# A change to a kernel

A Trainium2 kernel in raw Bass. Each change is traced through the code before it is run; then its result is given, and at the end why.

## The inputs

From the reference program:

~~~python
kernel_name = 'mk_conv_preact_d1_conv_nhwc192_6e5b9d'
_drawn_inputs = setup_inputs
def setup_inputs(seed: int = 0):
    np.random.seed(seed)
    _w = jnp.asarray
    def _rec_inputs():
        import jax
        import jax.numpy as jnp
        _gk = jax.random.key(seed)
        x = -4.65e-05 + 0.9999 * jax.random.normal(jax.random.fold_in(_gk, 1), (4, 256, 256, 192), jnp.float32)
        return x
    x = _rec_inputs()
    def _L0_conv_setup():
        import jax, jax.numpy as jnp
        import numpy as np
        WS = 8
        DR = 2
        HD = 32
        NHEAD = 6
        C = 192
        SHIFT = WS // 2
        DP = WS // DR
        NQ = WS * WS
        NK = DP * DP
        def _rel_index():
            coords = np.array([[i, j] for i in range(WS) for j in range(WS)])
            idx = coords[:, None, :] - coords[None, :, :] + WS - 1
            idx = idx[:, :WS * WS // DR // DR, :]
            return idx
        def _shift_mask(nh, nw):
            p, r, s = (WS, DR, WS - SHIFT)
            m = np.zeros((nh, nw, p, p, p // r, p // r), dtype=bool)
            m[-1, :, :s, :, s // r:, :] = True
            m[-1, :, s:, :, :s // r, :] = True
            m[:, -1, :, :s, :, s // r:] = True
            m[:, -1, :, s:, :, :s // r] = True
            return m.reshape(1, 1, nh * nw, p * p, (p // r) ** 2)
        key = jax.random.key(seed)
        ks = jax.random.split(key, 10)
        d = {}
        d['x'] = jax.random.normal(ks[0], (4, 256, 256, C), dtype=jnp.float32)
        sc = C ** (-0.5)
        d['Wq'] = jax.random.normal(ks[1], (C, C), dtype=jnp.float32) * sc
        d['bq'] = jax.random.normal(ks[2], (C,), dtype=jnp.float32) * 0.01
        d['Wk'] = jax.random.normal(ks[3], (C, C), dtype=jnp.float32) * sc
        d['bk'] = jax.random.normal(ks[4], (C,), dtype=jnp.float32) * 0.01
        d['Wv'] = jax.random.normal(ks[5], (C, C), dtype=jnp.float32) * sc
        d['bv'] = jax.random.normal(ks[6], (C,), dtype=jnp.float32) * 0.01
        d['Wo'] = jax.random.normal(ks[7], (C, C), dtype=jnp.float32) * sc
        d['bo'] = jax.random.normal(ks[8], (C,), dtype=jnp.float32) * 0.01
        d['rel_table'] = jax.random.normal(ks[9], (NHEAD, 2 * WS - 1, 2 * WS - 1), dtype=jnp.float32) * 0.02
        return d
    _L0_conv_all = _L0_conv_setup()
    _L0_conv_in = {k: v for k, v in _L0_conv_all.items() if k in ('Wq', 'bq', 'Wk', 'bk', 'Wv', 'bv', 'Wo', 'bo', 'rel_table', )}
    del _L0_conv_all
    return {
        "x": x,
        "L0_conv_Wq": _L0_conv_in["Wq"],
        "L0_conv_bq": _L0_conv_in["bq"],
        "L0_conv_Wk": _L0_conv_in["Wk"],
        "L0_conv_bk": _L0_conv_in["bk"],
        "L0_conv_Wv": _L0_conv_in["Wv"],
        "L0_conv_bv": _L0_conv_in["bv"],
        "L0_conv_Wo": _L0_conv_in["Wo"],
        "L0_conv_bo": _L0_conv_in["bo"],
        "L0_conv_rel_table": _L0_conv_in["rel_table"],
    }
def setup_inputs(seed=0):
    import zlib
    import numpy as np
    out = dict(_drawn_inputs(seed))
    spreads = {}
    factors = {'L0_conv_bq': 54.664,
     'L0_conv_bk': 64.0,
     'L0_conv_bv': 7.232,
     'L0_conv_bo': 7.412,
     'L0_conv_rel_table': 8.0}
    for name, (base, spread) in spreads.items():
        noise = np.random.default_rng([zlib.crc32(name.encode()), seed]).standard_normal(out[name].shape)
        drawn = base * np.exp(spread * noise) if base else spread * noise
        out[name] = jnp.asarray(drawn.astype(out[name].dtype))
    for name, factor in factors.items():
        out[name] = (out[name] * factor).astype(out[name].dtype)
    return out
~~~

## The kernel

This version passes the check below. Parts that the changes do not touch are left out, as marked.

~~~python
import numpy as np
import concourse.bass as bass
from concourse import mybir
from contextlib import ExitStack
F32 = mybir.dt.float32
F16 = mybir.dt.float16
ALU = mybir.AluOpType
ACT = mybir.ActivationFunctionType
AX = mybir.AxisListType
B, H, W, C = 4, 256, 256, 192
WS, SHIFT = 8, 4
HEADS, HD = 6, 32
NQ, NK = WS * WS, (WS // 2) ** 2
GROUPS, GC = 32, 6
EPS = 1e-5
ROWS = H // WS
WB = 8
BLOCKS = W // WS // WB
TOK = WB * NQ
CA, CB = 128, C - 128
HA, HB = CA // HD, CB // HD
KEYS = WB * NK
# ... lines 23 to 29 stand in the diff
            return ctx.enter_context(nc.sbuf_tensor(name, shape, dt))
        def sem(name):
            return ctx.enter_context(nc.semaphore(name))
        x_in = [sb(f"x_in{j}", [128, 4, C]) for j in range(BLOCKS)]
# ... lines 34 to 52 stand in the diff
        mask_left = sb("mask_left", [128, 128], F16)
        mask_left_last = sb("mask_left_last", [128, 128], F16)
        bias32 = sb("bias32", [128, HEADS, NK])
# ... lines 56 to 68 left out
        pick = sb("pick", [128, 2, GROUPS])
        picked = sb("picked", [128, 4, GROUPS])
        norm = sb("norm", [128, 4])
        norm_b = sb("norm_b", [128, 2])
# ... lines 73 to 78 stand in the diff
        s_bias = sem("s_bias")
        s_x = [sem(f"s_x{j}") for j in range(BLOCKS)]
        s_o = [sem(f"s_o{j}") for j in range(BLOCKS)]
# ... lines 82 to 94 stand in the diff
            return 2 * (1 if j < BLOCKS - 1 else 2) * (4 if last_row else 1)
        def counted(j, b, rows, full=0):
            usual, last = dmas(j, False), dmas(j, True)
            return 16 * usual * (b * ROWS + rows) + 16 * (last - usual) * (b + full)
        def stat_source(b, i):
            return bass.AP(tensor=x.tensor, offset=(b * H * W + i * ST) * C, ap=[[H * W // 128 * C, 128], [1, ST * C]])
        def pieces(dram, tile, b, i, j, last_row):
# ... lines 102 to 109 left out
                                      tile[4 * cx + cy:4 * (cx + ncx) - 3 + (3 if step == 1 else cy):step,
                                           2 * dy:2 * dy + 2, :].rearrange("p a c -> p (a c)")))
            assert len(found) == dmas(j, last_row)
# ... lines 113 to 123 stand in the diff
                    sp.dma_start(near, far).then_inc(s_x[j], 16)
            def store(b, i, j, last_row):
                found = pieces(out, x_out[j], b, i, j, last_row)
                for far, near in found:
                    sp.dma_start(far, near).then_inc(s_o[j], 16)
            for k in range(2):
                sp.dma_start(stat_x[k][:].rearrange("p t c -> p (t c)"), stat_source(0, k)).then_inc(s_stat[k], 16)
            with sp.Fori(1, ROWS // 2) as i:
                for k in range(2):
                    sp.wait_ge(v_stat[k], i)
# ... lines 134 to 137 left out
            for half in range(2):
                for m in range(4):
                    for cx in range(4):
                        for n1 in range(2):
# ... lines 142 to 145 left out
                            sp.dma_start(bias32[p:p + 4, :, 8 * n1:8 * n1 + 8], far).then_inc(s_bias, 16)
            def rows(b, with_stats):
                if with_stats:
                    sp.wait_ge(v_stat[0], b * ROWS + ROWS // 2)
                    sp.dma_start(stat_x[0][:].rearrange("p t c -> p (t c)"), stat_source(b + 1, 0)).then_inc(s_stat[0], 16)
                with sp.Fori(0, ROWS - 2) as i:
                    for j in range(BLOCKS):
                        sp.wait_ge(v_added[j], 2 * (b * ROWS + i + 1))
                        store(b, i, j, False)
                        load(b, i + 1, j, False)
                    if with_stats:
                        sp.wait_ge(v_stat[0], b * ROWS + i + 1 + ROWS // 2)
# ... lines 158 to 160 left out
                for j in range(BLOCKS):
                    sp.wait_ge(v_added[j], 2 * (b * ROWS + i + 1))
                    store(b, i, j, False)
                    load(b, i + 1, j, True)
                if with_stats:
                    sp.wait_ge(v_stat[0], b * ROWS + i + 1 + ROWS // 2)
                    sp.dma_start(stat_x[0][:].rearrange("p t c -> p (t c)"),
                                 stat_source(b + 1, i + 1)).then_inc(s_stat[0], 16)
                for j in range(BLOCKS):
                    sp.wait_ge(v_added[j], 2 * (b * ROWS + ROWS))
# ... lines 171 to 176 left out
            for j in range(BLOCKS):
                sp.wait_ge(s_o[j], counted(j, B, 0))
        @block.gpsimd
        def _(pool):
            steps = [0]
            def done(ins):
                steps[0] += 1
                ins.then_inc(s_setup_p, 1)
                pool.wait_ge(s_setup_p, steps[0])
            def select(view, pattern, base, cm, op, fill):
                done(nc.gpsimd.affine_select(out=view, in_=view, compare_op=op, fill=fill, base=base,
                                             pattern=pattern, channel_multiplier=cm))
            done(nc.gpsimd.memset(ident[:], 0.0))
            select(ident[:], [[-1, 128]], 0, 1, ALU.not_equal, 1.0)
            done(nc.gpsimd.memset(head_mask[:], 1.0))
            select(head_mask[:], [[-HD, HEADS]], 0, 1, ALU.is_ge, 0.0)
            select(head_mask[:], [[HD, HEADS]], HD - 1, -1, ALU.is_ge, 0.0)
# ... lines 194 to 200 stand in the diff
                    v = v[:, 1:2, :]
                for off in (0, 64):
                    select(v, [[0, v.shape[1]], [-1, 64]], -off, 1, ALU.not_equal, fill)
# ... lines 204 to 215 stand in the diff
            def done(ins):
# ... lines 217 to 227 stand in the diff
                return last
            with dve.Fori(0, ROWS // 2) as i:
                for k in range(2):
# ... lines 231 to 242 left out
            cm = col_mask[:].rearrange("p h (x z) -> p h x z", x=2)
            done(nc.vector.tensor_scalar(rm[:, :, 0], rm[:, :, 0], top[:, 2:3], None, ALU.add))
# ... lines 245 to 250 stand in the diff
                done(nc.vector.tensor_copy(high, source))
                done(nc.vector.tensor_tensor(low, source, high, ALU.subtract))
            nc.vector.tensor_copy(bias16[64:128], bias16_low[64:128]).then_inc(s_setup, 1)
            def normalisation(b):
                count = [0]
                def link(ins):
                    count[0] += 1
                    ins.then_inc(v_chain, 1)
                    dve.wait_ge(v_chain, 11 * b + count[0])
                dve.wait_ge(v_stat[1], ROWS // 2)
                dve.wait_ge(v_stat[0], ROWS // 2 + b * ROWS)
                nc.vector.memset(norm_b[:], 0.0)
                for g in range(GROUPS):
                    last = nc.vector.bn_aggr(part[:, g, :], stats[:, g].rearrange("p r s -> p (r s)"))
                last.then_inc(v_part, 1)
                dve.wait_ge(v_part, b + 1)
                dve.wait_ge(p_mean, b + 1)
# ... lines 268 to 270 left out
                nc.vector.tensor_tensor(group_tmp[:], group_tmp[:], part[:, :, 1], ALU.add).then_inc(v_dev, 1)
                dve.wait_ge(p_var, b + 1)
                nc.vector.tensor_tensor(spread[:], ps[:, BV + 1, GROUPS:2 * GROUPS], half_eps[:], ALU.add).then_inc(v_var, 1)
# ... lines 274 to 278 left out
                nc.vector.tensor_tensor(norm_b[:], norm[:, 0:2], norm[:, 2:4], ALU.mult).then_inc(v_norm, 1)
            def pool_keys(n, j, arrived):
                dve.wait_ge(s_x[j], arrived)
                dve.wait_ge(v_pool, n)
                nc.vector.tensor_tensor(pool_dx[:], x_in[j][:, 0:4:2, :], x_in[j][:, 1:4:2, :], ALU.max).then_inc(v_pool1, 1)
# ... lines 284 to 313 stand in the diff
                dve.wait_ge(v_sum, n + 1)
                dve.wait_ge(v_probs, n)
                nc.vector.reciprocal(inverse[:], total[:]).then_inc(v_inv, 1)
                dve.wait_ge(v_inv, n + 1)
                nc.vector.tensor_tensor(flat, flat, inverse[:, :, None].to_broadcast(wide), ALU.mult).then_inc(v_probs, 1)
            def add_input(n, j, stored):
# ... lines 320 to 350 stand in the diff
            with dve.Fori(0, B - 1) as b:
                image(b, True)
# ... lines 353 to 426 stand in the diff
            with act.Fori(0, B) as b:
                image(b)
        @block.tensor
# ... lines 430 to 465 stand in the diff
                if rho is not None:
                    flat = row_mask[:].rearrange("p v h n -> p (v h n)")
                    for g in range(PAIRS):
                        mm(o[:, g, :], mask_left[:], flat[:, bass.ds(rho * HK, HK)], False, False)
                if j == BLOCKS - 1:
# ... lines 471 to 514 stand in the diff
                    n = (b * ROWS + i) * BLOCKS + j
                    more = not (last_row and j == BLOCKS - 1)
# ... lines 517 to 533 stand in the diff
                            score(n + 1, 1, nj)
                        elif nj:
                            score(n + 1, None, nj)
                        else:
                            score(n + 1, (i + 2) // ROWS, nj)
                    project_out(n)
# ... lines 540 to 558 stand in the diff
_INS = ["x", "Wq", "bq", "Wk", "bk", "Wv", "bv", "Wo", "bo"]
def kernel(**inputs):
# ... lines 561 to 572 left out
~~~

## The check

Each version is built for the chip and then run in the instruction-level simulator with its race detector on. The run must end, and the outputs must be finite and agree with the reference within bounds. A version can fail by a data race, a semaphore race, a deadlock, NaN or inf, wrong values, a read of memory that it has not written, or a refusal by the build. The simulator fills memory that was never written with NaN and refuses most reads of bytes that still belong to an earlier tile. The race detector takes semaphore waits and drains, with what follows from them, as order. Queue order serves between TensorE's matmuls and transposes, except in the row-tile case below; on another engine it does not order a compute instruction's write after an earlier compute instruction's read, whatever the distance. It also counts as data races, when nothing orders them, two engines on one PSUM bank and 32-partition quadrant, reads included; two matmuls from different row tiles of one tiling mode into one bank and quadrant; and two Pool instructions in which different Q7 cores both read or both write the same 16 partitions, the cores being counted from each operand's start partition. A wait on an engine's compute instruction covers its earlier compute instructions. Most reads of SBUF or PSUM bytes last written under another tensor's name are refused, padding included.

## Change 1, to the kernel above

~~~diff
--- before.py
+++ after.py
@@ -23,7 +23,10 @@
 HK = HEADS * NK
 PAIRS = WB // 2
 ST = H * W // 128 // ROWS
-BIG = 16384.0
+UP = 16.0
+SCALE = HD ** -0.5
+BIG = 32768.0
+SELECT_DVE = (3, 7)
 def attention_kernel(nc, x, wq, bq, wk, bk, wv, bv, wo, bo, flipped_table, out):
     with ExitStack() as ctx:
         def sb(name, shape, dt=F32):
@@ -34,19 +37,31 @@
         x_out = [sb(f"x_out{j}", [128, 4, C]) for j in range(BLOCKS)]
         pool_dx = sb("pool_dx", [128, 2, C])
         pooled = sb("pooled", [128, C])
-        xn_a, xn_b = sb("xn_a", [CA, TOK]), sb("xn_b", [CB + 1, TOK])
-        xd_a, xd_b = sb("xd_a", [CA, KEYS]), sb("xd_b", [CB + 1, KEYS])
-        q_a, q_b = sb("q_a", [CA, TOK]), sb("q_b", [CB, TOK])
-        kbd_a, kbd_b = sb("kbd_a", [CA, WB, HA, NK]), sb("kbd_b", [CB, WB, HB, NK])
-        vbt_a, vbt_b = sb("vbt_a", [CA, WB, HEADS, NK]), sb("vbt_b", [CB, WB, HEADS, NK])
-        vbd = sb("vbd", [HK, WB, C])
+        z_a, z_b = sb("z_a", [CA, TOK]), sb("z_b", [CB, TOK])
+        zd_a, zd_b = sb("zd_a", [CA, KEYS]), sb("zd_b", [CB, KEYS])
+        xh_a, xl_a, xs_b = (sb(n, [128, TOK], F16) for n in ("xh_a", "xl_a", "xs_b"))
+        dh_a, dl_a, ds_b = (sb(n, [128, KEYS], F16) for n in ("dh_a", "dl_a", "ds_b"))
+        qh_a, ql_a, qs_b = (sb(n, [128, TOK], F16) for n in ("qh_a", "ql_a", "qs_b"))
+        ks_a, ks_b = (sb(n, [128, 2, KEYS], F16) for n in ("ks_a", "ks_b"))
+        kbd_a = sb("kbd_a", [128, 2, WB, HA, NK], F16)
+        kbd_b = sb("kbd_b", [128, 2, WB, HB, NK], F16)
+        v16 = sb("v16", [KEYS, 2, C], F16)
+        vbd = sb("vbd", [HK, WB, 2, C], F16)
         scores = sb("scores", [128, PAIRS, HEADS, NK])
         top = sb("top", [128, PAIRS * HEADS])
         total = sb("total", [128, PAIRS * HEADS])
         inverse = sb("inverse", [128, PAIRS * HEADS])
-        probs_t = sb("probs_t", [HK, TOK])
-        at_a, at_b = sb("at_a", [CA, TOK]), sb("at_b", [CB + 1, TOK])
-        weights = {n: (sb(f"w{n}_a", [CA, C]), sb(f"w{n}_b", [CB + 1, C])) for n in "qkvo"}
+        ph, pl = (sb(n, [HK, TOK], F16) for n in ("ph", "pl"))
+        ah_a, al_a, as_b = (sb(n, [128, TOK], F16) for n in ("ah_a", "al_a", "as_b"))
+        w16 = {n: sb(f"w16_{n}", [128, 4, C + (CB if n == "k" else 0)], F16) for n in "qkvo"}
+        w32_a, w32_b = sb("w32_a", [128, C]), sb("w32_b", [128, C])
+        qk_bias = sb("qk_bias", [128, 4])
+        row_bias32 = sb("row_bias32", [1, 2, C])
+        row_bias = sb("row_bias", [128, 2, C], F16)
+        ones_rows = sb("ones_rows", [128, 2, 128], F16)
+        mask_a = sb("mask_a", [128, HA, NK], F16)
+        mask_b = sb("mask_b", [128, HB, NK], F16)
+        spread_w = sb("spread_w", [128, WB, 2 * 80 + 48], F16)
         ident = sb("ident", [128, 128])
         head_mask = sb("head_mask", [128, HEADS])
         two_ident = sb("two_ident", [128, 128], F16)
@@ -73,6 +88,7 @@
         ps = ctx.enter_context(nc.psum_tensor("ps", [128, 8, 512], F32))
         BX, BQ, BK, BS, BV = 0, 2, 4, 5, 6
         s_const = sem("s_const")
+        s_split = sem("s_split")
         s_setup = sem("s_setup")
         s_setup_p = sem("s_setup_p")
         s_setup_v = sem("s_setup_v")
@@ -82,13 +98,15 @@
         s_stat = [sem(f"s_stat{k}") for k in range(2)]
         v_stat = [sem(f"v_stat{k}") for k in range(2)]
         v_added = [sem(f"v_added{j}") for j in range(BLOCKS)]
-        (p_xt, p_kx, p_q, p_kv, p_s, p_vt, p_pt, p_av, p_wo, p_mean, p_var) = [
-            sem(n) for n in "p_xt p_kx p_q p_kv p_s p_vt p_pt p_av p_wo p_mean p_var".split()]
-        (a_xn, a_xd, a_q, a_vt, a_exp, a_pt, a_av) = [
-            sem(n) for n in "a_xn a_xd a_q a_vt a_exp a_pt a_av".split()]
-        (v_pool1, v_pool, v_kv, v_vt, v_max, v_sub, v_sum, v_inv, v_probs, v_part, v_dev, v_var, v_norm,
-         v_chain) = [sem(n) for n in ("v_pool1 v_pool v_kv v_vt v_max v_sub v_sum v_inv v_probs v_part "
-                                      "v_dev v_var v_norm v_chain").split()]
+        (p_kx, p_xt, p_kv, p_qa, p_q, p_s, p_sel, p_pt, p_av, p_wo, p_mean, p_var) = [
+            sem(n) for n in "p_kx p_xt p_kv p_qa p_q p_s p_sel p_pt p_av p_wo p_mean p_var".split()]
+        (a_zd, a_z, a_kv, a_qa, a_qb, a_sel, a_exp, a_pt, a_ava, a_avb) = [
+            sem(n) for n in "a_zd a_z a_kv a_qa a_qb a_sel a_exp a_pt a_ava a_avb".split()]
+        (v_pool1, v_pool, v_dh, v_xh, v_ks, v_kbd, v_v, v_q, v_sel, v_max, v_sub, v_sum, v_inv, v_probs, v_pt,
+         v_av, v_part, v_dev, v_var, v_norm, v_chain) = [
+            sem(n) for n in ("v_pool1 v_pool v_dh v_xh v_ks v_kbd v_v v_q v_sel v_max v_sub v_sum v_inv v_probs "
+                             "v_pt v_av v_part v_dev v_var v_norm v_chain").split()]
+        g_dl, g_xl = sem("g_dl"), sem("g_xl")
         g_rstd = sem("g_rstd")
         block = ctx.enter_context(nc.Block())
         def dmas(j, last_row):
@@ -113,11 +131,19 @@
             return found
         @block.sync
         def _(sp):
-            for n, w, bb in (("q", wq, bq), ("k", wk, bk), ("v", wv, bv), ("o", wo, bo)):
-                wa, wb = weights[n]
-                sp.dma_start(wa[:], w[0:CA, :]).then_inc(s_const, 16)
-                sp.dma_start(wb[0:CB, :], w[CA:C, :]).then_inc(s_const, 16)
-                sp.dma_start(wb[CB:CB + 1, :], bb.rearrange("(a c) -> a c", a=1)).then_inc(s_const, 16)
+            for k, w in enumerate((wq, wk, wv, wo)):
+                if k:
+                    sp.wait_ge(s_split, k)
+                sp.dma_start(w32_a[:], w[0:CA, :]).then_inc(s_const, 16)
+                for half in (0, CB):
+                    sp.dma_start(w32_b[half:half + CB, :], w[CA:C, :]).then_inc(s_const, 16)
+            for k, w in enumerate((bq, bk)):
+                column = w.rearrange("(c a) -> c a", a=1)
+                sp.dma_start(qk_bias[:, 2 * k:2 * k + 1], column[0:CA]).then_inc(s_const, 16)
+                for half in (0, CB):
+                    sp.dma_start(qk_bias[half:half + CB, 2 * k + 1:2 * k + 2], column[CA:C]).then_inc(s_const, 16)
+            for k, w in enumerate((bv, bo)):
+                sp.dma_start(row_bias32[:, k, :], w.rearrange("(a c) -> a c", a=1)).then_inc(s_const, 16)
             def load(b, i, j, last_row):
                 found = pieces(x, x_in[j], b, i, j, last_row)
                 for far, near in found:
@@ -194,7 +220,7 @@
             done(nc.gpsimd.memset(pick[:], 1.0))
             select(pick[:], [[CA, 2], [-GC, GROUPS]], 0, 1, ALU.is_ge, 0.0)
             select(pick[:], [[-CA, 2], [GC, GROUPS]], GC - 1, -1, ALU.is_ge, 0.0)
-            for t, fill in ((two_ident, 1.0), (mask_left, BIG), (mask_left_last, BIG)):
+            for t, fill in ((two_ident, UP * UP), (mask_left, BIG), (mask_left_last, BIG)):
                 done(nc.gpsimd.memset(t[:], 0.0))
                 v = t[:].rearrange("p (a q) -> p a q", a=2)
                 if t is mask_left_last:
@@ -204,12 +230,27 @@
             for t, kv, bit in ((row_mask[:, 1], "y", 1), (col_mask[:], "x", 0)):
                 done(nc.gpsimd.memset(t, 0.0))
             done(nc.gpsimd.memset(row_mask[:, 0], 0.0))
+            done(nc.gpsimd.memset(spread_w[:], 0.0))
+            select(spread_w[:, :, 80:96], [[-NK, WB], [-1, NK]], 0, 1, ALU.not_equal, 1.0)
+            done(nc.gpsimd.memset(ones_rows[:], 0.0))
+            for k, one in enumerate((1.0, UP)):
+                for r in (0, 32):
+                    done(nc.gpsimd.memset(ones_rows[r:r + 1, k, :], one))
             done(nc.gpsimd.memset(averager[:], 1.0 / 128))
             done(nc.gpsimd.memset(power[:], -0.5))
             nc.gpsimd.memset(half_eps[:], EPS).then_inc(s_setup, 1)
+            def low_parts(n):
+                pool.wait_ge(v_dh, n + 1)
+                nc.gpsimd.tensor_tensor(dl_a[:], zd_a[:], dh_a[:], ALU.subtract)
+                nc.gpsimd.tensor_tensor(ds_b[CB:128, :], zd_b[:], ds_b[0:CB, :], ALU.subtract).then_inc(g_dl, 1)
+                pool.wait_ge(v_xh, n + 1)
+                nc.gpsimd.tensor_tensor(xl_a[:], z_a[:], xh_a[:], ALU.subtract)
+                nc.gpsimd.tensor_tensor(xs_b[CB:128, :], z_b[:], xs_b[0:CB, :], ALU.subtract).then_inc(g_xl, 1)
             with pool.Fori(0, B) as b:
                 pool.wait_ge(v_var, b + 1)
                 nc.gpsimd.tensor_tensor(group_mv[:, 1, :], spread[:], power[:], ALU.pow).then_inc(g_rstd, 1)
+                with pool.Fori(0, ROWS * BLOCKS) as n:
+                    low_parts(b * (ROWS * BLOCKS) + n)
         @block.vector
         def _(dve):
             steps = [0]
@@ -217,11 +258,27 @@
                 steps[0] += 1
                 ins.then_inc(s_setup_v, 1)
                 dve.wait_ge(s_setup_v, steps[0])
-            done(nc.vector.memset(xn_b[CB:CB + 1, :], 1.0))
-            done(nc.vector.memset(xd_b[CB:CB + 1, :], 1.0))
-            done(nc.vector.memset(at_b[CB:CB + 1, :], 1.0))
-            done(nc.vector.memset(vbt_a[:], 0.0))
-            done(nc.vector.memset(vbt_b[:], 0.0))
+            for t in (*w16.values(), row_bias, ks_b):
+                done(nc.vector.memset(t[:], 0.0))
+            for k, n in enumerate("qkvo"):
+                t = w16[n]
+                dve.wait_ge(s_const, 16 * 3 * (k + 1))
+                for w in (w32_a, w32_b):
+                    done(nc.vector.tensor_scalar(w[:], w[:], UP, None, ALU.mult))
+                rest = slice(0, CB) if n != "o" else slice(CB, 128)
+                for slot, w, rows in ((0, w32_a, slice(0, 128)), (2, w32_b, slice(0, 128))):
+                    done(nc.vector.tensor_copy(t[:, slot, 0:C], w[:]))
+                    rows = rows if slot == 0 else rest
+                    done(nc.vector.tensor_tensor(t[rows, slot + 1, 0:C], w[rows, :], t[rows, slot, 0:C], ALU.subtract))
+                if n == "k":
+                    done(nc.vector.tensor_copy(t[:, :, C:C + CB], t[:, :, CA:C]))
+                nc.vector.memset(top[:, 0:1], 0.0).then_inc(s_split, 1)
+                dve.wait_ge(s_split, k + 1)
+            dve.wait_ge(s_const, 16 * 20)
+            done(nc.vector.tensor_scalar(qk_bias[:], qk_bias[:], UP, None, ALU.mult))
+            done(nc.vector.tensor_scalar(row_bias32[:], row_bias32[:], UP, None, ALU.mult))
+            done(nc.vector.tensor_copy(row_bias[0:1], row_bias32[:]))
+            done(nc.vector.tensor_tensor(row_bias[32:33], row_bias32[:], row_bias[0:1], ALU.subtract))
             def take_in(k, row, groups):
                 for g in groups:
                     last = nc.vector.bn_stats(stats[:, g, row, :], stat_x[k][:, :, GC * g:GC * g + GC])
@@ -245,6 +302,10 @@
             done(nc.vector.tensor_scalar(rm[:, :, 1], rm[:, :, 1], top[:, 4:5], None, ALU.add))
             done(nc.vector.tensor_scalar(cm[:, :, 0], cm[:, :, 0], top[:, 3:4], None, ALU.add))
             done(nc.vector.tensor_scalar(cm[:, :, 1], cm[:, :, 1], top[:, 5:6], None, ALU.add))
+            done(nc.vector.tensor_copy(mask_a[:], head_mask[:, 0:HA, None].to_broadcast([128, HA, NK])))
+            done(nc.vector.tensor_tensor(mask_b[:], head_mask[:, 0:HB, None].to_broadcast([128, HB, NK]),
+                                         head_mask[:, HB:2 * HB, None].to_broadcast([128, HB, NK]), ALU.add))
+            done(nc.vector.tensor_scalar(bias32[:], bias32[:], 1.0 / SCALE, None, ALU.mult))
             for h in range(HEADS):
                 source = bias32[:, h].rearrange("p (y x) -> p x y", x=4)
                 high, low = (t[:, h].rearrange("p (x y) -> p x y", x=4) for t in (bias16, bias16_low))
@@ -284,30 +345,71 @@
                 dve.wait_ge(v_pool1, n + 1)
                 dve.wait_ge(p_kx, n)
                 nc.vector.tensor_tensor(pooled[:], pool_dx[:, 0], pool_dx[:, 1], ALU.max).then_inc(v_pool, 1)
+            def high_parts(n):
+                dve.wait_ge(a_zd, n + 1)
+                dve.wait_ge(p_kv, n)
+                nc.vector.tensor_copy(dh_a[:], zd_a[:])
+                nc.vector.tensor_copy(ds_b[0:CB, :], zd_b[:]).then_inc(v_dh, 1)
+                dve.wait_ge(a_z, n + 1)
+                dve.wait_ge(p_q, n)
+                nc.vector.tensor_copy(xh_a[:], z_a[:])
+                nc.vector.tensor_copy(xs_b[0:CB, :], z_b[:]).then_inc(v_xh, 1)
             def keys_values(n):
-                dve.wait_ge(p_kv, n + 1)
+                dve.wait_ge(a_kv, n + 1)
+                dve.wait_ge(v_kbd, n)
+                nc.vector.scalar_tensor_tensor(ks_a[:, 1, :], ps[:, BK, 0:KEYS], qk_bias[:, 2:3], ks_a[:, 0, :],
+                                               ALU.add, ALU.subtract)
+                nc.vector.scalar_tensor_tensor(ks_b[0:CB, 1, :], ps[0:CB, BK, KEYS:2 * KEYS], qk_bias[0:CB, 3:4],
+                                               ks_b[0:CB, 0, :], ALU.add, ALU.subtract).then_inc(v_ks, 1)
+                nc.vector.tensor_tensor(v16[:, 1, :], ps[:, BK, 2 * KEYS:2 * KEYS + C], v16[:, 0, :],
+                                        ALU.subtract).then_inc(v_v, 1)
+                dve.wait_ge(v_ks, n + 1)
                 dve.wait_ge(p_s, n)
-                dve.wait_ge(p_vt, 4 * n)
-                for k, (t, rows, heads, h0) in enumerate(((kbd_a, CA, HA, 0), (kbd_b, CB, HB, 0),
-                                                          (vbt_a, CA, HA, 0), (vbt_b, CB, HB, HA))):
-                    source = ps[0:rows, BK, KEYS * k:KEYS * k + KEYS].rearrange("p (w n) -> p w n", n=NK)
+                for t, source, mask, heads in ((kbd_a, ks_a, mask_a, HA), (kbd_b, ks_b, mask_b, HB)):
+                    wide = [128, 2 * WB, heads, NK]
                     last = nc.vector.tensor_tensor(
-                        t[:, :, h0:h0 + heads, :],
-                        source[:, :, None, :].to_broadcast([rows, WB, heads, NK]),
-                        head_mask[0:rows, None, 0:heads, None].to_broadcast([rows, WB, heads, NK]), ALU.mult)
-                    if k == 1:
-                        last.then_inc(v_kv, 1)
-                last.then_inc(v_vt, 1)
-            def softmax(n):
-                flat = scores[:].rearrange("p g h n -> p (g h) n")
+                        t[:].rearrange("p s w h n -> p (s w) h n"),
+                        source[:].rearrange("p s (w n) -> p (s w) n", n=NK)[:, :, None, :].to_broadcast(wide),
+                        mask[:, None, :, :].to_broadcast(wide), ALU.mult)
+                last.then_inc(v_kbd, 1)
+            def queries(n):
+                dve.wait_ge(a_qa, n + 1)
+                nc.vector.scalar_tensor_tensor(ql_a[:], ps[:, BQ, :], qk_bias[:, 0:1], qh_a[:], ALU.add, ALU.subtract)
+                for half in range(2):
+                    cols = slice(TOK // 2 * half, TOK // 2 * (half + 1))
+                    dve.wait_ge(a_qb, 2 * n + half + 1)
+                    last = nc.vector.scalar_tensor_tensor(
+                        qs_b[CB:128, cols], ps[CB * half:CB * half + CB, BQ + 1, 0:TOK // 2],
+                        qk_bias[CB * half:CB * half + CB, 1:2], qs_b[0:CB, cols], ALU.add, ALU.subtract)
+                last.then_inc(v_q, 1)
+            def spread_values(n):
+                dve.wait_ge(p_av, n)
+                for w in SELECT_DVE:
+                    dve.wait_ge(p_sel, WB * n + w + 1)
+                    nc.vector.tensor_copy(vbd[:, w].rearrange("p s c -> p (s c)"),
+                                          ps[0:HK, BV + w % 2, 0:2 * C]).then_inc(v_sel, 1)
+            def probs_low(n):
+                dve.wait_ge(a_pt, n + 1)
+                dve.wait_ge(p_av, n)
+                nc.vector.tensor_tensor(pl[:], ps[0:HK, BS, :], ph[:], ALU.subtract).then_inc(v_pt, 1)
+            def attended_low(n):
+                dve.wait_ge(p_wo, n)
+                dve.wait_ge(a_ava, n + 1)
+                nc.vector.tensor_tensor(al_a[:], ps[:, BX, :], ah_a[:], ALU.subtract)
+                dve.wait_ge(a_avb, n + 1)
+                nc.vector.tensor_tensor(as_b[0:CB, :], ps[CB:128, BX + 1, :], as_b[CB:128, :],
+                                        ALU.subtract).then_inc(v_av, 1)
+            flat = scores[:].rearrange("p g h n -> p (g h) n")
+            wide = [128, PAIRS * HEADS, NK]
+            def softmax_head(n):
                 source = ps[:, BS, 0:PAIRS * HK].rearrange("p (a n) -> p a n", n=NK)
-                wide = [128, PAIRS * HEADS, NK]
                 dve.wait_ge(p_s, n + 1)
                 dve.wait_ge(v_sub, n)
                 nc.vector.tensor_reduce(top[:], source, AX.X, ALU.max).then_inc(v_max, 1)
                 dve.wait_ge(v_max, n + 1)
                 dve.wait_ge(p_pt, n)
                 nc.vector.tensor_tensor(flat, source, top[:, :, None].to_broadcast(wide), ALU.subtract).then_inc(v_sub, 1)
+            def softmax_tail(n):
                 dve.wait_ge(a_exp, n + 1)
                 dve.wait_ge(v_inv, n)
                 nc.vector.tensor_reduce(total[:], flat, AX.X, ALU.add).then_inc(v_sum, 1)
@@ -320,31 +422,45 @@
                 dve.wait_ge(p_wo, n + 1)
                 dve.wait_ge(s_o[j], stored)
                 for k in range(2):
-                    nc.vector.tensor_tensor(x_out[j][:, 2 * k:2 * k + 2, :],
-                                            ps[:, BQ + k, 0:2 * C].rearrange("p (m c) -> p m c", m=2),
-                                            x_in[j][:, 2 * k:2 * k + 2, :], ALU.add).then_inc(v_added[j], 1)
+                    nc.vector.scalar_tensor_tensor(x_out[j][:, 2 * k:2 * k + 2, :],
+                                                   ps[:, BQ + k, 0:2 * C].rearrange("p (m c) -> p m c", m=2),
+                                                   1.0 / (UP * UP), x_in[j][:, 2 * k:2 * k + 2, :],
+                                                   ALU.mult, ALU.add).then_inc(v_added[j], 1)
             def row(b, i, with_stats, last_row):
                 for j in range(BLOCKS):
                     n = (b * ROWS + i) * BLOCKS + j
-                    softmax(n)
-                    if not (last_row and j == BLOCKS - 1):
-                        keys_values(n + 1)
-                    add_input(n, j, counted(j, b, i))
+                    more = not (last_row and j == BLOCKS - 1)
+                    softmax_tail(n)
+                    if more:
+                        high_parts(n + 1)
+                    probs_low(n)
+                    spread_values(n)
                     if j < BLOCKS - 2:
                         pool_keys(n + 2, j + 2, counted(j + 2, b, i + 1, int(last_row)))
                     elif not last_row:
                         pool_keys(n + 2, j - 2, counted(j - 2, b, i + 2, (i + 2) // ROWS))
+                    if more:
+                        keys_values(n + 1)
+                        queries(n + 1)
+                    attended_low(n)
                     if with_stats:
                         if j == 0:
                             dve.wait_ge(s_stat[0], 16 * (ROWS // 2 + b * ROWS + i + 1))
                         last = take_in(0, i, range(8 * j, 8 * j + 8))
                         if j == BLOCKS - 1:
                             last.then_inc(v_stat[0], 1)
+                    if more:
+                        softmax_head(n + 1)
+                    add_input(n, j, counted(j, b, i))
             def image(b, with_stats):
                 normalisation(b)
                 for j in range(2):
                     pool_keys(b * ROWS * BLOCKS + j, j, counted(j, b, 1))
-                keys_values(b * ROWS * BLOCKS)
+                n = b * ROWS * BLOCKS
+                high_parts(n)
+                keys_values(n)
+                queries(n)
+                softmax_head(n)
                 with dve.Fori(0, ROWS - 1) as i:
                     row(b, i, with_stats, False)
                 row(b, ROWS - 1, with_stats, True)
@@ -353,74 +469,80 @@
             image(B - 1, False)
         @block.scalar
         def _(act):
-            def split(t, order):
-                if order == "cells":
-                    return t.rearrange("p (w m c) -> p m w c", w=WB, m=4)
-                return t.rearrange("p (m w c) -> p w m c", w=WB, m=4)
             def norm_x(n):
                 act.wait_ge(p_xt, n + 1)
-                act.wait_ge(p_q, n)
-                nc.scalar.activation(xn_a[:], ps[:, BX, :], ACT.Identity, bias=norm_b[:, 0:1], scale=norm[:, 0:1])
-                nc.scalar.activation(xn_b[0:CB, :], ps[0:CB, BX + 1, :], ACT.Identity,
-                                     bias=norm_b[0:CB, 1:2], scale=norm[0:CB, 1:2]).then_inc(a_xn, 1)
+                act.wait_ge(v_xh, n)
+                act.wait_ge(g_xl, n)
+                nc.scalar.activation(z_a[:], ps[:, BX, :], ACT.Identity, bias=norm_b[:, 0:1], scale=norm[:, 0:1])
+                nc.scalar.activation(z_b[:], ps[0:CB, BX + 1, :], ACT.Identity,
+                                     bias=norm_b[0:CB, 1:2], scale=norm[0:CB, 1:2]).then_inc(a_z, 1)
             def norm_keys(n):
                 act.wait_ge(p_kx, n + 1)
-                act.wait_ge(p_kv, n)
-                nc.scalar.activation(xd_a[:],
-                                     ps[:, BK, 0:KEYS], ACT.Identity,
-                                     bias=norm_b[:, 0:1], scale=norm[:, 0:1])
-                nc.scalar.activation(xd_b[0:CB, :],
-                                     ps[0:CB, BK, KEYS:2 * KEYS],
-                                     ACT.Identity, bias=norm_b[0:CB, 1:2], scale=norm[0:CB, 1:2]).then_inc(a_xd, 1)
+                act.wait_ge(v_dh, n)
+                act.wait_ge(g_dl, n)
+                nc.scalar.activation(zd_a[:], ps[:, BK, 0:KEYS], ACT.Identity, bias=norm_b[:, 0:1], scale=norm[:, 0:1])
+                nc.scalar.activation(zd_b[:], ps[0:CB, BK, KEYS:2 * KEYS], ACT.Identity,
+                                     bias=norm_b[0:CB, 1:2], scale=norm[0:CB, 1:2]).then_inc(a_zd, 1)
+            def keys_values(n):
+                act.wait_ge(p_kv, n + 1)
+                act.wait_ge(v_kbd, n)
+                act.wait_ge(p_sel, WB * n)
+                nc.scalar.activation(ks_a[:, 0, :], ps[:, BK, 0:KEYS], ACT.Identity, bias=qk_bias[:, 2:3])
+                nc.scalar.activation(ks_b[:, 0, :], ps[:, BK, KEYS:2 * KEYS], ACT.Identity, bias=qk_bias[:, 3:4])
+                nc.scalar.activation(v16[:, 0, :], ps[:, BK, 2 * KEYS:2 * KEYS + C], ACT.Copy).then_inc(a_kv, 1)
             def queries(n):
+                act.wait_ge(p_qa, n + 1)
+                act.wait_ge(p_s, n)
+                nc.scalar.activation(qh_a[:], ps[:, BQ, :], ACT.Identity, bias=qk_bias[:, 0:1]).then_inc(a_qa, 1)
                 act.wait_ge(p_q, n + 1)
-                act.wait_ge(p_s, n)
-                nc.scalar.activation(split(q_a[:], "cells"), ps[:, BQ, :].rearrange("p (m w c) -> p m w c", w=WB, m=4),
-                                     ACT.Copy, scale=HD ** -0.5)
-                nc.scalar.activation(split(q_b[:], "cells"),
-                                     ps[0:CB, BQ + 1, :].rearrange("p (m w c) -> p m w c", w=WB, m=4),
-                                     ACT.Copy, scale=HD ** -0.5).then_inc(a_q, 1)
+                for half in range(2):
+                    nc.scalar.activation(qs_b[0:CB, TOK // 2 * half:TOK // 2 * (half + 1)],
+                                         ps[CB * half:CB * half + CB, BQ + 1, 0:TOK // 2],
+                                         ACT.Identity, bias=qk_bias[CB * half:CB * half + CB, 1:2]).then_inc(a_qb, 1)
             def values(n):
                 act.wait_ge(p_av, n)
-                for k in range(4):
-                    act.wait_ge(p_vt, 4 * n + k + 1)
-                    nc.scalar.activation(vbd[:, 2 * k:2 * k + 2, :].rearrange("p w c -> p (w c)"),
-                                         ps[0:HK, BV + k % 2, 0:2 * C], ACT.Copy).then_inc(a_vt, 1)
+                for w in range(WB):
+                    if w not in SELECT_DVE:
+                        act.wait_ge(p_sel, WB * n + w + 1)
+                        nc.scalar.activation(vbd[:, w].rearrange("p s c -> p (s c)"),
+                                             ps[0:HK, BV + w % 2, 0:2 * C], ACT.Copy).then_inc(a_sel, 1)
             def exps(n):
                 act.wait_ge(v_sub, n + 1)
                 nc.scalar.activation(scores[:].rearrange("p g h n -> p (g h n)"),
-                                     scores[:].rearrange("p g h n -> p (g h n)"), ACT.Exp).then_inc(a_exp, 1)
+                                     scores[:].rearrange("p g h n -> p (g h n)"), ACT.Exp,
+                                     scale=SCALE / (UP * UP)).then_inc(a_exp, 1)
             def probs(n):
                 act.wait_ge(p_pt, n + 1)
                 act.wait_ge(p_av, n)
-                nc.scalar.activation(probs_t[:], ps[0:HK, BV, :], ACT.Copy).then_inc(a_pt, 1)
+                nc.scalar.activation(ph[:], ps[0:HK, BS, :], ACT.Copy).then_inc(a_pt, 1)
             def attended(n):
                 act.wait_ge(p_av, n + 1)
                 act.wait_ge(p_wo, n)
-                nc.scalar.activation(split(at_a[:], "windows"), ps[:, BX, :].rearrange("p (w m c) -> p w m c", w=WB, m=4),
-                                     ACT.Copy)
-                nc.scalar.activation(split(at_b[0:CB, :], "windows"),
-                                     ps[0:CB, BX + 1, :].rearrange("p (w m c) -> p w m c", w=WB, m=4),
-                                     ACT.Copy).then_inc(a_av, 1)
+                nc.scalar.activation(ah_a[:], ps[:, BX, :], ACT.Copy).then_inc(a_ava, 1)
+                nc.scalar.activation(as_b[CB:128, :], ps[CB:128, BX + 1, :], ACT.Copy).then_inc(a_avb, 1)
             def row(b, i, last_row):
                 for j in range(BLOCKS):
                     n = (b * ROWS + i) * BLOCKS + j
                     more = not (last_row and j == BLOCKS - 1)
-                    exps(n)
-                    values(n)
                     if more:
                         norm_keys(n + 1)
                         norm_x(n + 1)
                     probs(n)
-                    if more:
+                    values(n)
+                    if more:
+                        keys_values(n + 1)
                         queries(n + 1)
                     attended(n)
+                    if more:
+                        exps(n + 1)
             def image(b):
                 n = b * ROWS * BLOCKS
                 act.wait_ge(v_norm, b + 1)
                 norm_keys(n)
                 norm_x(n)
+                keys_values(n)
                 queries(n)
+                exps(n)
                 with act.Fori(0, ROWS - 1) as i:
                     row(b, i, False)
                 row(b, ROWS - 1, True)
@@ -430,36 +552,47 @@
         def _(pe):
             def mm(o, left, right, start, stop):
                 return nc.tensor.matmul(o, left, right, start=start, stop=stop, skip_group_check=True)
+            def tokens(t, w):
+                return t.rearrange("p (m w c) -> p m w c", w=WB, c=NK)[:, :, w, :]
             def transposes(n, j, arrived):
                 pe.wait_ge(s_x[j], arrived)
                 pe.wait_ge(v_pool, n + 1)
-                pe.wait_ge(v_vt, n)
+                pe.wait_ge(v_v, n)
                 nc.tensor.transpose(ps[0:CA, BK, 0:KEYS], pooled[:, 0:CA], ident[:])
                 nc.tensor.transpose(ps[0:CB, BK, KEYS:2 * KEYS], pooled[:, CA:C], ident[:]).then_inc(p_kx, 1)
                 for m in range(4):
-                    nc.tensor.transpose(ps[0:CA, BX, 128 * m:128 * m + 128], x_in[j][:, m, 0:CA], ident[:])
-                    last = nc.tensor.transpose(ps[0:CB, BX + 1, 128 * m:128 * m + 128], x_in[j][:, m, CA:C], ident[:])
+                    columns = [ps[0:rows, BX + k, :].rearrange("p (w m c) -> p w m c", w=WB, c=NK)[:, :, m, :]
+                               for k, rows in enumerate((CA, CB))]
+                    nc.tensor.transpose(columns[0], x_in[j][:, m, 0:CA], ident[:])
+                    last = nc.tensor.transpose(columns[1], x_in[j][:, m, CA:C], ident[:])
                 last.then_inc(p_xt, 1)
-            def project(n):
-                pe.wait_ge(a_xd, n + 1)
-                for k, w in enumerate("kv"):
-                    wa, wb = weights[w]
-                    for chunk, (lo, hi) in enumerate(((0, CA), (CA, C))):
-                        o = ps[0:hi - lo, BK, (2 * k + chunk) * KEYS:(2 * k + chunk + 1) * KEYS]
-                        mm(o, wa[:, lo:hi], xd_a[:], True, False)
-                        last = mm(o, wb[:, lo:hi], xd_b[:], False, True)
-                last.then_inc(p_kv, 1)
-                pe.wait_ge(a_xn, n + 1)
-                wa, wb = weights["q"]
-                for chunk, (lo, hi) in enumerate(((0, CA), (CA, C))):
-                    o = ps[0:hi - lo, BQ + chunk, :]
-                    mm(o, wa[:, lo:hi], xn_a[:], True, False)
-                    last = mm(o, wb[:, lo:hi], xn_b[:], False, True)
+            def products(o, pairs):
+                for k, (left, right) in enumerate(pairs):
+                    last = mm(o, left, right, k == 0, k == len(pairs) - 1)
+                return last
+            def project_keys(n):
+                pe.wait_ge(v_dh, n + 1)
+                pe.wait_ge(g_dl, n + 1)
+                operand = [(0, dh_a), (1, dh_a), (0, dl_a), (2, ds_b), (3, ds_b)]
+                for lo in (0, CA):
+                    products(ps[:, BK, lo:lo + KEYS], [(w16["k"][:, s, lo:lo + 128], t[:]) for s, t in operand])
+                products(ps[:, BK, 2 * KEYS:2 * KEYS + C], [(ones_rows[:, 0, :], row_bias[:, 0, :])] +
+                         [(t[:], w16["v"][:, s, :]) for s, t in operand]).then_inc(p_kv, 1)
+            def project_queries(n):
+                pe.wait_ge(v_xh, n + 1)
+                pe.wait_ge(g_xl, n + 1)
+                operand = [(0, xh_a), (1, xh_a), (2, xs_b), (3, xs_b), (0, xl_a)]
+                products(ps[:, BQ, :], [(w16["q"][:, s, 0:CA], t[:]) for s, t in operand]).then_inc(p_qa, 1)
+                for k, (s, t) in enumerate(operand):
+                    for half in range(2):
+                        last = mm(ps[CB * half:CB * half + CB, BQ + 1, 0:TOK // 2], w16["q"][:, s, CA:C],
+                                  t[:, TOK // 2 * half:TOK // 2 * (half + 1)], k == 0, k == len(operand) - 1)
                 last.then_inc(p_q, 1)
             def score(n, rho, j):
                 pe.wait_ge(v_sub, n)
-                pe.wait_ge(a_q, n + 1)
-                pe.wait_ge(v_kv, n + 1)
+                pe.wait_ge(v_pt, n)
+                pe.wait_ge(v_q, n + 1)
+                pe.wait_ge(v_kbd, n + 1)
                 o = ps[:, BS, 0:PAIRS * HK].rearrange("p (g k) -> p g k", g=PAIRS)
                 mm(o, two_ident[:], bias16[:].rearrange("p h n -> p (h n)")[:, None, :].to_broadcast([128, PAIRS, HK]),
                    True, False)
@@ -471,44 +604,58 @@
                     mm(o[:, PAIRS - 1, :], mask_left_last[:], col_mask[:].rearrange("p h n -> p (h n)"), False, False)
                 for w in range(WB):
                     p = 64 * (w % 2)
-                    mm(o[p:p + 64, w // 2, 0:HA * NK], q_a[:, NQ * w:NQ * w + NQ],
-                       kbd_a[:, w].rearrange("p h n -> p (h n)"), False, False)
-                    last = mm(o[p:p + 64, w // 2, HA * NK:HK], q_b[:, NQ * w:NQ * w + NQ],
-                              kbd_b[:, w].rearrange("p h n -> p (h n)"), False, w >= WB - 2)
+                    cols = slice(NQ * w, NQ * w + NQ)
+                    k_high, k_low = (kbd_a[:, s, w].rearrange("p h n -> p (h n)") for s in range(2))
+                    for left, right in ((qh_a, k_high), (qh_a, k_low), (ql_a, k_high)):
+                        mm(o[p:p + 64, w // 2, 0:HA * NK], left[:, cols], right, False, False)
+                    for s in range(2):
+                        last = mm(o[p:p + 64, w // 2, HA * NK:HK], qs_b[:, cols],
+                                  kbd_b[:, s, w].rearrange("p h n -> p (h n)"), False, s == 1 and w >= WB - 2)
                 last.then_inc(p_s, 1)
+            def selected(n, w):
+                if w in SELECT_DVE:
+                    pe.wait_ge(v_sel, len(SELECT_DVE) * n + SELECT_DVE.index(w) + 1)
+                else:
+                    mine = [k for k in range(WB) if k not in SELECT_DVE]
+                    pe.wait_ge(a_sel, len(mine) * n + mine.index(w) + 1)
             def values(n):
-                pe.wait_ge(v_vt, n + 1)
-                pe.wait_ge(a_pt, n)
-                for k in range(4):
-                    pe.wait_ge(a_vt, 4 * n + k - 1) if k else pe.wait_ge(a_vt, 4 * n)
-                    for w in (0, 1):
-                        nc.tensor.transpose(ps[0:HK, BV + k % 2, C * w:C * w + CA],
-                                            vbt_a[:, 2 * k + w].rearrange("p h n -> p (h n)"), ident[:])
-                        last = nc.tensor.transpose(ps[0:HK, BV + k % 2, C * w + CA:C * w + C],
-                                                   vbt_b[:, 2 * k + w].rearrange("p h n -> p (h n)"), ident[0:CB, 0:CB])
-                    last.then_inc(p_vt, 1)
+                pe.wait_ge(v_v, n + 1)
+                for w in range(WB):
+                    if w < 2:
+                        pe.wait_ge(a_sel, (WB - len(SELECT_DVE)) * n)
+                        pe.wait_ge(v_sel, len(SELECT_DVE) * n)
+                    else:
+                        selected(n, w - 2)
+                    o = ps[:, BV + w % 2, 0:2 * C].rearrange("p (s c) -> p s c", s=2)
+                    for h in range(HEADS):
+                        at = 80 - NK * h
+                        last = mm(o[:, :, HD * h:HD * h + HD], spread_w[:, w, at:at + 128],
+                                  v16[:, :, HD * h:HD * h + HD], True, True)
+                    last.then_inc(p_sel, 1)
             def probs(n):
                 pe.wait_ge(v_probs, n + 1)
-                pe.wait_ge(a_vt, 4 * n + 3)
                 for g in range(PAIRS):
-                    last = nc.tensor.transpose(ps[0:HK, BV, 128 * g:128 * g + 128],
+                    last = nc.tensor.transpose(ps[0:HK, BS, 128 * g:128 * g + 128],
                                                scores[:, g].rearrange("p h n -> p (h n)"), ident[:])
                 last.then_inc(p_pt, 1)
             def attend(n):
-                pe.wait_ge(a_pt, n + 1)
-                pe.wait_ge(a_vt, 4 * n + 4)
+                pe.wait_ge(v_pt, n + 1)
+                selected(n, WB - 2)
+                selected(n, WB - 1)
                 for w in range(WB):
-                    mm(ps[0:CA, BX, NQ * w:NQ * w + NQ], vbd[:, w, 0:CA], probs_t[:, NQ * w:NQ * w + NQ], True, True)
-                    last = mm(ps[0:CB, BX + 1, NQ * w:NQ * w + NQ], vbd[:, w, CA:C],
-                              probs_t[:, NQ * w:NQ * w + NQ], True, True)
+                    cols = slice(NQ * w, NQ * w + NQ)
+                    for bank, c in ((BX, 0), (BX + 1, C - 128)):
+                        last = products(tokens(ps[:, bank, :], w), [(vbd[:, w, s, c:c + 128], t[:, cols])
+                                                            for s, t in ((0, ph), (0, pl), (1, ph))])
                 last.then_inc(p_av, 1)
             def project_out(n):
-                pe.wait_ge(a_av, n + 1)
-                wa, wb = weights["o"]
+                pe.wait_ge(v_av, n + 1)
                 for m in range(4):
-                    o = ps[:, BQ + m // 2, C * (m % 2):C * (m % 2) + C]
-                    mm(o, at_a[:, 128 * m:128 * m + 128], wa[:], True, False)
-                    last = mm(o, at_b[:, 128 * m:128 * m + 128], wb[:], False, True)
+                    cols = slice(128 * m, 128 * m + 128)
+                    last = products(ps[:, BQ + m // 2, C * (m % 2):C * (m % 2) + C],
+                                    [(ones_rows[:, 1, :], row_bias[:, 1, :])] +
+                                    [(t[:, cols], w16["o"][:, s, :])
+                                     for s, t in ((0, ah_a), (1, ah_a), (0, al_a), (2, as_b), (3, as_b))])
                 last.then_inc(p_wo, 1)
             def row(b, i, last_row):
                 for j in range(BLOCKS):
@@ -517,17 +664,19 @@
                     nj = (j + 1) % BLOCKS
                     arrived = (counted(nj, b, i + 1, int(last_row)) if nj else
                                counted(nj, b, i + 2, (i + 2) // ROWS))
-                    values(n)
-                    if more:
-                        pe.wait_ge(a_av, n)
+                    if more:
+                        pe.wait_ge(v_av, n)
                         transposes(n + 1, nj, arrived)
                     probs(n)
-                    if more:
+                    values(n)
+                    if more:
+                        project_keys(n + 1)
                         if j:
                             pe.wait_ge(v_added[j - 1], 2 * (b * ROWS + i + 1))
                         else:
                             pe.wait_ge(v_added[BLOCKS - 1], 2 * (b * ROWS + i))
-                        project(n + 1)
+                        project_queries(n + 1)
+                        pe.wait_ge(a_z, n + 2)
                     attend(n)
                     if more:
                         if last_row:
@@ -540,19 +689,19 @@
             def image(b):
                 n = b * ROWS * BLOCKS
                 pe.wait_ge(v_part, b + 1)
-                pe.wait_ge(a_vt, 4 * n)
+                pe.wait_ge(v_sel, len(SELECT_DVE) * n)
                 mm(ps[:, BV + 1, 0:GROUPS], averager[:], part[:, :, 0], True, True).then_inc(p_mean, 1)
                 pe.wait_ge(v_dev, b + 1)
                 mm(ps[:, BV + 1, GROUPS:2 * GROUPS], averager[:], group_tmp[:], True, True).then_inc(p_var, 1)
-                pe.wait_ge(a_av, n)
+                pe.wait_ge(v_av, n)
                 pe.wait_ge(v_added[BLOCKS - 1], 2 * b * ROWS)
                 transposes(n, 0, counted(0, b, 1))
-                project(n)
+                project_keys(n)
+                project_queries(n)
                 score(n, None, 0)
                 with pe.Fori(0, ROWS - 1) as i:
                     row(b, i, False)
                 row(b, ROWS - 1, True)
-            pe.wait_ge(s_const, 16 * 12)
             pe.wait_ge(s_setup, 2)
             with pe.Fori(0, B) as b:
                 image(b)
~~~

### Trace

1. Hunks, in order.
 - Constants: `UP`, `SCALE`, a new `BIG`, `SELECT_DVE`.
 - Buffers: fp32 operands become fp16 high/low parts (`xh_a`, `xs_b`, `qs_b`, `ks_a`, `vbd`, `w16`); `w32_a`/`w32_b` staging, `qk_bias`, `row_bias`, `spread_w` are new.
 - Semaphores: `s_split`, `g_dl`, `g_xl` and renamed PE, ACT and DVE ones.
 - SP: weights are staged through one `w32` pair; biases follow on `s_const`.
 - Pool: `spread_w`, `ones_rows`, `low_parts` in a nested loop.
 - DVE setup: weight splitting, `mask_a`, `mask_b`, scaled `bias32`.
 - DVE body: `high_parts`, `keys_values`, `queries`, `spread_values`, `probs_low`, `attended_low`, split softmax, scaled `add_input`.
 - ACT: writes z and the high parts; `Exp` takes the scale.
 - PE: split products into banks BX=0,1, BQ=2,3, BK=4, BS=5, BV=6,7; new row order; the old `s_const` wait is gone.

2. Sizes: BLOCKS = 256/8/8 = 4, TOK = 512, KEYS = 128, HA = 4, HB = 2, HK = 96, PAIRS = 4. `w16["k"]` is 256 columns wide, so `lo:lo+128` for lo = 0 and 128 stays inside. In BK the groups take columns 0:128, 128:256 and 256:448, all below 512. The space sum is skipped: `vbd` was 8·192·4 = 6144 bytes and is 8·2·192·2 = 6144, and most other operands halve each part.

3. Do the split weights match their operands? For q, k, v, `rest` is rows 0:64, and `xs_b`/`ds_b` hold high in 0:64 and low in 64:128. Slot 2 carries the high weight on both halves, slot 3 the low weight on the high half only, zeros elsewhere from the setup memset. For "o", `rest` is 64:128 and `as_b` holds high in 64:128. The terms agree.

4. Weight staging by hand. Trip k = 0: three DMAs, 48 in total, and DVE waits for 48; SP starts trip 1 only after `sp.wait_ge(s_split, k)` with k = 1. Trips 1 and 2 run alike, reaching 96 and 144. Trip 3 issues DMAs 10 to 12 and DVE waits for 16·3·4 = 192. Does anything else increment `s_const` by then? SP goes straight on to the `qk_bias` and `row_bias32` DMAs, eight of them, each `.then_inc(s_const, 16)`, with no wait. Those can supply increments while part of the third triple is still in flight. The Trainium skill's DMA page says completion is not FIFO per issuing engine and that a shared semaphore can pass its threshold early. So `dve.wait_ge(s_const, 16 * 3 * (k + 1))` at k = 3 can be met by different increments, and `w32_a`/`w32_b` may be read before the output weights land. This is a semaphore race at run time, if the kernel reaches a run.

5. The new DVE operands, one by one.
 - `ks_a` low: in0 PSUM from partition 0, scalar `qk_bias[:, 2:3]` from 0, in1 `ks_a` from 0. Agreement.
 - `ks_b` low: everything starts at 0.
 - `ql_a`: everything starts at 0.
 - `qs_b` low, half = 0: in0 `ps[0:64, 3, 0:256]`, scalar `qk_bias[0:64, 1:2]`, in1 `qs_b[0:64, 0:256]`, output from 64. The SBUF inputs both start at 0.
 - half = 1: in0 `ps[64:128, 3, 0:256]`, scalar `qk_bias[CB * half:CB * half + CB, 1:2]` = rows 64:128, in1 `qs_b[0:CB, cols]` = rows 0:64. Here the two SBUF inputs, pointer scalar and in1, start at partitions 64 and 0.

6. Is that last operand set legal? The Trainium skill's VectorE page says that the compiler back end compares the start partitions of the SBUF inputs of `scalar_tensor_tensor`, the pointer scalar included, and refuses with NCC_IBIR297 when they differ. Its exemption is for a pointer scalar that lies in PSUM; `qk_bias = sb("qk_bias", [128, 4])` is in SBUF. The instruction is emitted in `queries(n)`, called from every `image` and `row`. The differing starts are static, so the refusal does not depend on a schedule.

7. Other two-input DVE instructions. `attended_low` takes `ps[CB:128, BX + 1, :]` with `as_b[CB:128, :]`, only one input from SBUF. The weight subtraction takes `w[rows, :]` and `t[rows, slot, 0:C]` from the same rows. `row_bias[32:33]` is computed from two inputs at row 0. `mask_b` reads `head_mask` twice from 0. `add_input` has an immediate and one SBUF tensor. Only `queries` at half 1 mixes starts.

8. PSUM sharing in `queries`: ACT reads BQ+1 partitions 64:128 for half 1 while DVE may read partitions 0:64 for half 0. The quadrants differ, and `dve.wait_ge(a_qb, 2 * n + half + 1)` gives 1 then 2 for n = 0. On BQ, DVE waits for `a_qa` ≥ n + 1 before reading. No conflict appears.

9. Value selection, n = 0: PE writes w = 0, 1 to banks 6, 7; w = 2 waits `selected(0, 0)`, that is `a_sel` ≥ 1. For w = 5, `selected(0, 3)` waits `v_sel` ≥ 1, given by the copy of w = 3. `attend` waits for w = 6 (`a_sel` ≥ 6) and w = 7 (`v_sel` ≥ 2). ACT makes 6 copies per block and DVE 2, so the counts close. `spread_w` slices start at 80 − 16h: h = 0 ends at 208, the width, and h = 5 starts at 0.

10. Block order, first trip: PE runs `transposes(1)`, `probs(0)`, `values(0)`, `project_keys(1)`. ACT runs `norm_keys(1)`, `norm_x(1)`, `probs(0)`, `values(0)`. DVE runs `softmax_tail(0)`, `high_parts(1)`, `probs_low(0)`, `spread_values(0)`. PE needs `v_dh` ≥ 2, which needs `a_zd` ≥ 2, which needs `p_kx` ≥ 2 from the first PE call. `values(0)` does not need DVE's later `v_v` for n = 1. No cycle shows.

11. Weighing. The `s_const` threshold at the fourth weight is a real semaphore hazard, but it belongs to the run. The half-1 `scalar_tensor_tensor` in `queries`, with SBUF inputs at partitions 64 and 0, is a static operand fault that a build for the chip meets first. The forecast is a refusal by the build, with the semaphore race next should the build let that instruction through.

Verdict before the run: the build refuses it (chance of passing: 4 in 100).

### Result

The version failed with a semaphore race.

~~~text
SemaphoreRace: DVE (I-1344) waits for semaphore $100 s_const >= 192, which can be met by SP (I-64) (incremented it to 160), SP (I-65) (incremented it to 176), SP (I-66) (incremented it to 192) and also by SP (I-68) (incremented it to 224), SP (I-69) (incremented it to 240), SP (I-70) (incremented it to 256): on hardware the wait may pass after either.
~~~

## Trying a fix

Step 4 found this fault. DVE I-1344 is `dve.wait_ge(s_const, 16 * 3 * (k + 1))` at k = 3. SP I-64 to I-66 are the fourth weight's DMAs, counted to 192; I-68 to I-70 are bias DMAs, counted to 256. A repair must order the bias increments after that wait.

~~~diff
--- before.py
+++ after.py
@@ -138,4 +138,5 @@
                 for half in (0, CB):
                     sp.dma_start(w32_b[half:half + CB, :], w[CA:C, :]).then_inc(s_const, 16)
+            sp.wait_ge(s_split, 4)
             for k, w in enumerate((bq, bk)):
                 column = w.rearrange("(c a) -> c a", a=1)
~~~

`s_split` reaches 4 only after DVE has passed the wait for 192, so no bias increment can serve it. The count closes at 12 + 8 = 20 DMAs, and the fourth split needs nothing from the biases, so no deadlock follows. The larger risk is hidden: in `low_parts`, `dl_a[:]` and `ds_b[CB:128, :]` are written by different Pool cores on partitions 64 to 127 with no wait between. The mixed starts of step 5 remain a smaller one. Chance of passing: 30 in 100.

The patched version failed with a data race.

~~~text
RaceCondition: Serialization hazard (Pool instruction with Q7 core 4 writing SBUF partitions 64-79 then Pool instruction with Q7 core 0 writing SBUF partitions 64-79): the earlier instruction is Pool instruction #38 and engine Pool is only synchronized with Pool instructions through #37 when the current instruction issues; two Q7 cores both reading, or both writing, the same 16 SBUF partitions at the same time can corrupt data and hang the Pool engine (seen on trn2 hardware). Make the Pool engine wait for the earlier instruction's completion before it issues the current one.
Earlier instruction:
I-1274 :  PL TensorTensor wait:S[v_dh]>=R[Pool_tmp_1271] out=[dt.float16@dl_a_set:[[128, 128], [1, 128]]] in=[dt.float32@zd_a_set:[[128, 128], [1, 128]], dt.float16@dh_a_set:[[128, 128], [1, 128]]] op=AluOpType.subtract 
Current instruction:
[cut]
~~~

### A second try, on top of the first

The first fault is gone: the run now stops at a data race that it hid. I-1274, Pool #38, writes `dl_a[:]`, with core 4 on partitions 64-79. The current instruction is cut; likely it is the next one, whose output `ds_b[CB:128, :]` starts at 64, so that core 0 writes 64-79. Pool is synchronized only through #37, since `dl_a` increments nothing. The `low_parts` lines of change 1 brought this in. The same slip stands between `ds_b` and `xl_a`, `xl_a` and `xs_b`, and `xs_b` and the next block's `dl_a` or the next image's `ALU.pow`. A repair can supply a Pool wait after each of the four subtractions. Extra increments on `g_dl` or `g_xl` would upset ACT's and PE's counts, so the two first subtractions get a semaphore of their own.

~~~diff
--- before.py
+++ after.py
@@ -107,5 +107,5 @@
             sem(n) for n in ("v_pool1 v_pool v_dh v_xh v_ks v_kbd v_v v_q v_sel v_max v_sub v_sum v_inv v_probs "
                              "v_pt v_av v_part v_dev v_var v_norm v_chain").split()]
-        g_dl, g_xl = sem("g_dl"), sem("g_xl")
+        g_dl, g_xl, g_low = sem("g_dl"), sem("g_xl"), sem("g_low")
         g_rstd = sem("g_rstd")
         block = ctx.enter_context(nc.Block())
@@ -243,9 +243,13 @@
             def low_parts(n):
                 pool.wait_ge(v_dh, n + 1)
-                nc.gpsimd.tensor_tensor(dl_a[:], zd_a[:], dh_a[:], ALU.subtract)
+                nc.gpsimd.tensor_tensor(dl_a[:], zd_a[:], dh_a[:], ALU.subtract).then_inc(g_low, 1)
+                pool.wait_ge(g_low, 2 * n + 1)
                 nc.gpsimd.tensor_tensor(ds_b[CB:128, :], zd_b[:], ds_b[0:CB, :], ALU.subtract).then_inc(g_dl, 1)
+                pool.wait_ge(g_dl, n + 1)
                 pool.wait_ge(v_xh, n + 1)
-                nc.gpsimd.tensor_tensor(xl_a[:], z_a[:], xh_a[:], ALU.subtract)
+                nc.gpsimd.tensor_tensor(xl_a[:], z_a[:], xh_a[:], ALU.subtract).then_inc(g_low, 1)
+                pool.wait_ge(g_low, 2 * n + 2)
                 nc.gpsimd.tensor_tensor(xs_b[CB:128, :], z_b[:], xs_b[0:CB, :], ALU.subtract).then_inc(g_xl, 1)
+                pool.wait_ge(g_xl, n + 1)
             with pool.Fori(0, B) as b:
                 pool.wait_ge(v_var, b + 1)
~~~

Each subtraction is now complete before the next Pool instruction issues. `g_low` rises by two per block, to 2n + 1 and 2n + 2, over all 512 blocks, and every new wait is for an instruction already issued by Pool, so none can deadlock. The counts of `g_dl` and `g_xl` stay as they were. What remains is a fault that this one hid, in the many new waits on PSUM and fp16 buffers or in the values. Chance of passing: 70 in 100.

The patched version passed the check.

The run confirms both repairs together in the simulator; the patched version was not run on a chip. The first repair holds the bias DMAs, and every SP DMA after them, until the fourth split is done. The first try's "must order the bias increments after that wait" is too strict: a semaphore of their own for the biases, or an order after the increments that the wait counts, would also remove the race. The claim that "the same slip stands" between `xs_b` and the next `dl_a` or `ALU.pow` is false: `g_xl` already reaches Pool through PE's `p_qa`, then ACT and DVE. The closing `g_xl` wait adds no order; three waits suffice. The mixed starts in `queries` remain.

## Why change 1 failed

The Trainium skill's DMA page gives the first rule: DMAs in flight on one semaphore can meet a wait before the awaited one has landed. An increment is harmless if it is ordered after the wait, or after the increments that the wait counted. Before the change PE waited for the whole sum of `s_const`, so every increment was needed.

The second rule is on the skill's GPSIMD page: consecutive Pool instructions are not a barrier between Q7 cores. The message applies this to two cores that both read, or both write, the same 16 partitions: the later instruction must be ordered after the completion of the earlier one. Before the change `low_parts` did not exist.

A chip could be harmed: the DMA page reports stale partitions on trn2 from a shared semaphore. Here DVE could scale and split `w32_a` or `w32_b` before `wo` has wholly landed. For the Pool pair, the message names corrupt data and a hang of the Pool engine, seen on trn2.

The trace in hindsight. Step 4 found the first race, though its "third triple" should read fourth. Step 11 lost the forecast by ranking above it the refusal that step 6 had drawn.

Step 6 is right that `qk_bias[CB * half:CB * half + CB, 1:2]` starts at 64 and `qs_b[0:CB, cols]` at 0 when half = 1. It assumed that this check's build applies the NCC_IBIR297 test that the VectorE page ascribes to the compiler back end. The patched version still holds that instruction and passed, so this check's build does not refuse it.

Step 1 names Pool's `low_parts`, but no step traced its cores; the first try's forecast did, and the next run reported that race.

To carry over. When DMAs are staged through one semaphore with intermediate waits, check for each wait, the last stage's included, whether later DMAs on that semaphore can be issued before it is met; such an increment is safe only if the wait needs it, or if it is ordered after the wait or after the increments that the wait counts. For consecutive Pool instructions, compare the start partitions of their operands: where they differ, work out whether different cores both read, both write, or read after a write on the same partitions, and look for an order after the earlier one's completion, which may also come through other engines' waits.
